# First grid cell's convolution on TensorE: both strip units computed together with 32-row matmuls

A Trainium2 kernel in raw Bass, reviewed for correctness before it was run.

## The reference

~~~python
import numpy as np
import jax
import jax.numpy as jnp
def _softmax(x, axis=-1):
    return jax.nn.softmax(x, axis=axis)
def _gelu(x):
    return jax.nn.gelu(x, approximate=True)
def _silu(x):
    return jax.nn.silu(x)
def _sigmoid(x):
    return jax.nn.sigmoid(x)
def _layernorm(x, axis=-1, eps=1e-05):
    m = jnp.mean(x, axis=axis, keepdims=True)
    v = jnp.var(x, axis=axis, keepdims=True)
    return (x - m) / jnp.sqrt(v + eps)
def _scatter_add(tgt, idx, src, axis=0):
    return tgt.at[idx].add(src)
def _segment_sum(src, seg, n):
    return jax.ops.segment_sum(src, seg, n)
kernel_name = 'mk_conv_preact_d4_conv_nchw16_r2_c6fa05'
def setup_inputs(seed: int=0):
    np.random.seed(seed)
    _w = jnp.asarray
    def _rec_inputs():
        import jax
        import jax.numpy as jnp
        _gk = jax.random.key(seed)
        x = -0.0002023 + 1 * jax.random.normal(jax.random.fold_in(_gk, 1), (8, 16, 112, 112), jnp.float32)
        return x
    x = _rec_inputs()
    def _L0_conv_setup():
        import jax, jax.numpy as jnp
        import numpy as np
        P = 4
        NH = 16
        HD = 1
        C = NH * HD
        def _rel_indices(p):
            coords = np.stack(np.meshgrid(np.arange(p), np.arange(p), indexing='ij')).reshape(2, -1)
            rel = coords[:, :, None] - coords[:, None, :] + (p - 1)
            return rel
        _REL_IDX = _rel_indices(P)
        key = jax.random.key(seed)
        ks = jax.random.split(key, 6)
        B, H, W = (8, 112, 112)
        x = jax.random.normal(ks[0], (B, C, H, W), dtype=jnp.float32)
        w_qkv = jax.random.normal(ks[1], (3 * C, C), dtype=jnp.float32) * 0.1
        w_proj = jax.random.normal(ks[2], (C, C), dtype=jnp.float32) * 0.1
        b_proj = jax.random.normal(ks[3], (C,), dtype=jnp.float32) * 0.02
        rel_pos_h = jax.random.normal(ks[4], (2 * P - 1, HD), dtype=jnp.float32) * 0.02
        rel_pos_w = jax.random.normal(ks[5], (2 * P - 1, HD), dtype=jnp.float32) * 0.02
        return {'x': x, 'w_qkv': w_qkv, 'w_proj': w_proj, 'b_proj': b_proj, 'rel_pos_h': rel_pos_h, 'rel_pos_w': rel_pos_w}
    _L0_conv_all = _L0_conv_setup()
    _L0_conv_in = {k: v for k, v in _L0_conv_all.items() if k in ('w_qkv', 'w_proj', 'b_proj', 'rel_pos_h', 'rel_pos_w')}
    del _L0_conv_all
    def _L1_conv_setup():
        import jax, jax.numpy as jnp
        import numpy as np
        from jax import lax
        C_OUT, C_IN, KH, KW = (16, 16, 3, 3)
        STRIDE = (1, 1)
        PADDING = ((1, 1), (1, 1))
        DILATION = (1, 1)
        key = jax.random.key(seed)
        kx, kw = jax.random.split(key)
        x = jax.random.normal(kx, (8, C_IN, 256, 256), dtype=jnp.float32)
        weight = jax.random.normal(kw, (C_OUT, C_IN * KH * KW), dtype=jnp.float32) * 0.1
        return {'x': x, 'weight': weight}
    _L1_conv_all = _L1_conv_setup()
    _L1_conv_in = {k: v for k, v in _L1_conv_all.items() if k in ('weight',)}
    del _L1_conv_all
    def _L2_conv_setup():
        import jax, jax.numpy as jnp
        import numpy as np
        from jax import lax
        NUM_COLS = 4
        NUM_ROWS = 4
        C = 16
        K = 3
        B, H, Wd = (8, 64, 64)
        W_SCALE = 0.05
        def _cell(w, bias, ins):
            if len(ins) < 3:
                pad_shape = (ins[0].shape[0], (3 - len(ins)) * C) + ins[0].shape[2:]
                ins = ins + [jnp.zeros(pad_shape, dtype=ins[0].dtype)]
            x = jnp.concatenate(ins, axis=1)
            y = lax.conv_general_dilated(x, w, window_strides=(1, 1), padding='SAME', dimension_numbers=('NCHW', 'OIHW', 'NCHW'))
            y = jax.nn.relu(y + bias[None, :, None, None])
            right, up, down = jnp.split(y, 3, axis=1)
            return (right, up, down)
        key = jax.random.key(seed)
        k1, k2 = jax.random.split(key, 2)
        x = jax.random.normal(k1, (B, C, H, Wd), dtype=jnp.float32)
        W = jax.random.normal(k2, (NUM_COLS, NUM_ROWS, 3 * C, 3 * C, K, K), dtype=jnp.float32) * W_SCALE
        b = jnp.zeros((NUM_COLS, NUM_ROWS, 3 * C), dtype=jnp.float32)
        return {'input_tensor': x, 'W': W, 'b': b}
    _L2_conv_all = _L2_conv_setup()
    _L2_conv_in = {k: v for k, v in _L2_conv_all.items() if k in ('W', 'b')}
    del _L2_conv_all
    def _L3_conv_setup():
        import jax, jax.numpy as jnp
        from jax import lax
        import numpy as np
        ACTBIT = 8
        B, CIN, COUT, H, W, K = (32, 16, 16, 128, 128, 3)
        key = jax.random.key(seed)
        k1, k2, k3, k4 = jax.random.split(key, 4)
        x = jax.random.normal(k1, (B, CIN, H, W), dtype=jnp.float32)
        weight_int8 = jnp.round(jnp.clip(jax.random.normal(k2, (COUT, CIN, K, K)) * 40.0, -127.0, 127.0)).astype(jnp.float32)
        delta = jax.random.randint(k3, (COUT,), -8, -4).astype(jnp.float32)
        scale_weight = jnp.exp2(delta).astype(jnp.float32)
        bias = jax.random.normal(k4, (COUT,), dtype=jnp.float32)
        return {'x': x, 'weight_int8': weight_int8, 'scale_weight': scale_weight, 'bias': bias}
    _L3_conv_all = _L3_conv_setup()
    _L3_conv_in = {k: v for k, v in _L3_conv_all.items() if k in ('weight_int8', 'scale_weight', 'bias')}
    del _L3_conv_all
    return {'x': x, 'L0_conv_w_qkv': _L0_conv_in['w_qkv'], 'L0_conv_w_proj': _L0_conv_in['w_proj'], 'L0_conv_b_proj': _L0_conv_in['b_proj'], 'L0_conv_rel_pos_h': _L0_conv_in['rel_pos_h'], 'L0_conv_rel_pos_w': _L0_conv_in['rel_pos_w'], 'L1_conv_weight': _L1_conv_in['weight'], 'L2_conv_W': _L2_conv_in['W'], 'L2_conv_b': _L2_conv_in['b'], 'L3_conv_weight_int8': _L3_conv_in['weight_int8'], 'L3_conv_scale_weight': _L3_conv_in['scale_weight'], 'L3_conv_bias': _L3_conv_in['bias']}
def reference(x, L0_conv_w_qkv, L0_conv_w_proj, L0_conv_b_proj, L0_conv_rel_pos_h, L0_conv_rel_pos_w, L1_conv_weight, L2_conv_W, L2_conv_b, L3_conv_weight_int8, L3_conv_scale_weight, L3_conv_bias):
    import jax
    import jax.numpy as jnp
    def _L0_conv_ref(x, w_qkv, w_proj, b_proj, rel_pos_h, rel_pos_w):
        import jax, jax.numpy as jnp
        import numpy as np
        P = 4
        NH = 16
        HD = 1
        C = NH * HD
        def _rel_indices(p):
            coords = np.stack(np.meshgrid(np.arange(p), np.arange(p), indexing='ij')).reshape(2, -1)
            rel = coords[:, :, None] - coords[:, None, :] + (p - 1)
            return rel
        _REL_IDX = _rel_indices(P)
        B, Cc, H, W = x.shape
        hp, wp = (H // P, W // P)
        scale = HD ** (-0.5)
        qkv = jnp.einsum('bchw,oc->bohw', x, w_qkv)
        qkv = qkv.reshape(B, 3, NH, HD, H, W).transpose(1, 0, 2, 4, 5, 3)
        qkv = qkv.reshape(3, B, NH, hp, P, wp, P, HD).transpose(0, 1, 2, 3, 5, 4, 6, 7)
        qkv = qkv.reshape(3, B, NH, hp * wp, P * P, HD)
        q, k, v = (qkv[0], qkv[1], qkv[2])
        attn = jnp.einsum('bhnpd,bhnqd->bhnpq', q, k) * scale
        bias = (rel_pos_h[_REL_IDX[0]] + rel_pos_w[_REL_IDX[1]]).reshape(P * P, P * P)
        attn = jax.nn.softmax(attn + bias, axis=-1)
        out = jnp.einsum('bhnpq,bhnqd->bhnpd', attn, v)
        out = out.reshape(B, NH, hp, wp, P, P, HD).transpose(0, 1, 2, 4, 3, 5, 6)
        out = out.reshape(B, NH * HD, H, W)
        out = jnp.einsum('bchw,oc->bohw', out, w_proj) + b_proj[None, :, None, None]
        return out
    def _L1_conv_ref(x, weight):
        import jax, jax.numpy as jnp
        import numpy as np
        from jax import lax
        C_OUT, C_IN, KH, KW = (16, 16, 3, 3)
        STRIDE = (1, 1)
        PADDING = ((1, 1), (1, 1))
        DILATION = (1, 1)
        w = weight.reshape(C_OUT, C_IN, KH, KW)
        out = lax.conv_general_dilated(x, w, window_strides=STRIDE, padding=PADDING, rhs_dilation=DILATION, dimension_numbers=('NCHW', 'OIHW', 'NCHW'), feature_group_count=1)
        return out
    def _L2_conv_ref(input_tensor, W, b):
        import jax, jax.numpy as jnp
        import numpy as np
        from jax import lax
        NUM_COLS = 4
        NUM_ROWS = 4
        C = 16
        K = 3
        B, H, Wd = (8, 64, 64)
        W_SCALE = 0.05
        def _cell(w, bias, ins):
            if len(ins) < 3:
                pad_shape = (ins[0].shape[0], (3 - len(ins)) * C) + ins[0].shape[2:]
                ins = ins + [jnp.zeros(pad_shape, dtype=ins[0].dtype)]
            x = jnp.concatenate(ins, axis=1)
            y = lax.conv_general_dilated(x, w, window_strides=(1, 1), padding='SAME', dimension_numbers=('NCHW', 'OIHW', 'NCHW'))
            y = jax.nn.relu(y + bias[None, :, None, None])
            right, up, down = jnp.split(y, 3, axis=1)
            return (right, up, down)
        outs = [None] * NUM_ROWS
        for col in range(NUM_COLS):
            for row in range(NUM_ROWS):
                if col == 0:
                    ins = [input_tensor] if row == 0 else [outs[row - 1][-1]]
                elif row == 0:
                    ins = [outs[row][0], outs[row + 1][1]]
                elif row == NUM_ROWS - 1:
                    ins = [outs[row][0], outs[row - 1][-1]]
                else:
                    ins = [outs[row][0], outs[row + 1][1], outs[row - 1][-1]]
                outs[row] = _cell(W[col, row], b[col, row], ins)
        return outs[-1][0]
    def _L3_conv_ref(x, weight_int8, scale_weight, bias):
        import jax, jax.numpy as jnp
        from jax import lax
        import numpy as np
        ACTBIT = 8
        B, CIN, COUT, H, W, K = (32, 16, 16, 128, 128, 3)
        n = 2.0 ** (ACTBIT - 1) - 1.0
        x_cl = jnp.transpose(x, (0, 2, 3, 1))
        scale_input = jnp.max(jnp.abs(x_cl)) / 2.0 ** (ACTBIT - 1)
        x_q = jnp.round(jnp.clip(x_cl / scale_input, -n, n))
        w_hwio = jnp.transpose(weight_int8, (2, 3, 1, 0))
        acc = lax.conv_general_dilated(x_q, w_hwio, window_strides=(1, 1), padding=((1, 1), (1, 1)), dimension_numbers=('NHWC', 'HWIO', 'NHWC'))
        out = acc * (scale_input * scale_weight) + bias
        return jnp.transpose(out, (0, 3, 1, 2))
    def _gn(v, G=8, eps=1e-05):
        B_, C_, H_, W_ = v.shape
        g = v.reshape(B_, G, C_ // G, H_, W_)
        m = jnp.mean(g, axis=(2, 3, 4), keepdims=True)
        s = jnp.var(g, axis=(2, 3, 4), keepdims=True)
        return ((g - m) / jnp.sqrt(s + eps)).reshape(v.shape)
    def _ln_c(v, eps=1e-06):
        m = jnp.mean(v, axis=1, keepdims=True)
        s = jnp.var(v, axis=1, keepdims=True)
        return (v - m) / jnp.sqrt(s + eps)
    def _ln_t(v, eps=1e-05):
        m = jnp.mean(v, axis=-1, keepdims=True)
        s = jnp.var(v, axis=-1, keepdims=True)
        return (v - m) / jnp.sqrt(s + eps)
    def _to_tokens(v):
        B_, C_, H_, W_ = v.shape
        return v.reshape(B_, C_, H_ * W_).transpose(0, 2, 1)
    def _from_tokens(t, like):
        B_, C_, H_, W_ = like.shape
        return t.transpose(0, 2, 1).reshape(B_, C_, H_, W_)
    x = x + _L0_conv_ref(_gn(x), L0_conv_w_qkv, L0_conv_w_proj, L0_conv_b_proj, L0_conv_rel_pos_h, L0_conv_rel_pos_w)
    x = x + _L1_conv_ref(_gn(x), L1_conv_weight)
    x = x + _L2_conv_ref(_gn(x), L2_conv_W, L2_conv_b)
    x = x + _L3_conv_ref(_gn(x), L3_conv_weight_int8, L3_conv_scale_weight, L3_conv_bias)
    return x
_drawn_inputs = setup_inputs
def setup_inputs(seed=0):
    import zlib
    import numpy as np
    out = dict(_drawn_inputs(seed))
    spreads = {'L2_conv_b': (0.0, 0.1)}
    factors = {'L0_conv_b_proj': 3.65,
     'L0_conv_rel_pos_h': 42.839,
     'L0_conv_rel_pos_w': 64.0,
     'L2_conv_W': 3.127,
     'L3_conv_bias': 4.187}
    for name, (base, spread) in spreads.items():
        noise = np.random.default_rng([zlib.crc32(name.encode()), seed]).standard_normal(out[name].shape)
        drawn = base * np.exp(spread * noise) if base else spread * noise
        out[name] = jnp.asarray(drawn.astype(out[name].dtype))
    for name, factor in factors.items():
        out[name] = (out[name] * factor).astype(out[name].dtype)
    return out
~~~

## The kernel before

This version passed the check below.

Parts that the change does not touch are left out, as marked.

~~~python
import numpy as np
import concourse.bass as bass
from concourse import mybir
from contextlib import ExitStack
FP32 = mybir.dt.float32
BF16 = mybir.dt.bfloat16
ALU = mybir.AluOpType
ACT = mybir.ActivationFunctionType
AX = mybir.AxisListType
B, CH, H, W = 8, 16, 112, 112
PW = 4
WPX = PW * PW
BLK = 8
BROWS = H // 4
XW = W // 2
BP = BLK * CH
WROWS = BROWS // PW
CHUNK = PW * XW
NWIN = XW // PW
SUBS = 2
SW = NWIN // SUBS
NSUB = WROWS * SUBS
G = H // 2
HG = G // 2
XP = W + 2
EPS = 1e-5
COLS, ROWS = 4, 4
RIGHT, UP, DOWN = 0, 1, 2
NQ = 4
QG = G // NQ
QX = W // NQ
QN = QG * QX
# ... lines 33 to 40 left out
CELLS = [(c, r) for c in range(COLS) for r in range(ROWS)]
LAST = (COLS - 1, ROWS - 1)
HALF_OF = {(0, 0): 1, (0, 1): 0, (0, 2): 1, (1, 0): 2, (1, 1): 0, (2, 0): 1, (2, 1): 0, (3, 0): 1, (3, 1): 0}
INPUT = ("input", 2)
# ... lines 45 to 50 left out
def in_places(col, row):
# ... lines 52 to 54 left out
    return got + ([out_place(col, row - 1, DOWN)] if has_single(col, row) else [])
def single_place(col, row):
    return in_places(col, row)[-1]
def strips_of(col, row, u):
    return (u, u + 2) if has_single(col, row) else (2 * u, 2 * u + 1)
BODY = [((3, 0), 1), ((2, 2), 1), ((3, 1), 1), ((2, 3), 1), ((0, 0), 0), ((3, 2), 1), ((0, 1), 0), ((3, 3), 1),
        ((0, 2), 0), ((1, 0), 0), ((0, 3), 0), ((1, 1), 0), ((1, 2), 0), ((2, 0), 0), ((1, 3), 0), ((2, 1), 0)]
EARLY_BODY = [x for x in BODY if not x[1]]
LATE_BODY = [x for x in BODY if x[1]]
def units_of(body):
    return [(cell, o, u) for cell, late in body for o in cell_outs(*cell) for u in range(2)]
UNITS_F, UNITS, UNITS_L = units_of(EARLY_BODY), units_of(BODY), units_of(LATE_BODY)
NF, NB, NL = len(UNITS_F), len(UNITS), len(UNITS_L)
NS = NF + (B - 1) * NB + NL
def body_of(m):
    return (EARLY_BODY if m < 0 else LATE_BODY if m == B - 1 else BODY) if isinstance(m, int) else BODY
def units_in(m):
    return units_of(body_of(m))
def unit_base(m):
    return 0 if isinstance(m, int) and m < 0 else m * NB + NF
def n_dmas(key):
    return 2 if key[0] == "pair" else 6
# ... lines 77 to 93 left out
HALOS = count_halos()
def halo_values(m, what):
    if isinstance(m, int):
        return [(key, 16 * v) for key, v in HALOS[m, what]]
    got = []
# ... lines 99 to 103 left out
PE_FIRST = {0: [("qkv", 0, 0), ("conv1", 0, 0), ("conv1", 1, 0), ("mean2", 0, 0), ("var2", 0, 0), ("qkv", 1, 0)],
# ... lines 105 to 110 left out
PE_MID = {2: [("qkv", 1, 0)], 7: [("proj", 0, 0), ("qkv", 2, 0)], 12: [("proj", 1, 0), ("qkv", 3, 0)],
# ... lines 112 to 115 left out
PE_BEFORE = {2: [("qkv", 1, 0)], 7: [("proj", 0, 0), ("qkv", 2, 0)], 12: [("proj", 1, 0), ("qkv", 3, 0)],
# ... lines 117 to 120 left out
ACT_FIRST = {0: [("qkv", 0, 0), ("exp", 0, 0), ("qkv", 1, 0), ("exp", 1, 0)], 3: [("exp", 2, 0)],
# ... lines 122 to 125 left out
ACT_MID = {2: [("qkv", 1, 0), ("exp", 1, 0)], 5: [("exp", 2, 0)], 7: [("qkv", 2, 0), ("exp", 3, 0)],
# ... lines 127 to 130 left out
ACT_BEFORE = {2: [("qkv", 1, 0), ("exp", 1, 0)], 5: [("exp", 2, 0)], 7: [("qkv", 2, 0), ("exp", 3, 0)],
# ... lines 132 to 134 left out
SP_FIRST = {1: [("xb", 1), ("input", 0)], 30: [("xa", 2)], 44: [("conv1", 1)], 47: [("xb", 2)],
            49: [("input", 1)]}
SP_MID = {35: [("x3", -1)], 48: [("xa", 2)], 63: [("conv1", 1)], 66: [("xb", 2)], 67: [("input", 1)]}
SP_BEFORE = {35: [("x3", -1)], 62: [("conv1", 1)], 67: [("input", 1)]}
SP_LATE = {35: [("x3", -1)]}
SP_LAST = {NL - 4: [("last", 0)]}
SHARED_FIRST, SHARED_MID, SHARED_LATE, SHARED_LAST = [], [(0, 0), (0, 1), (0, 2), (0, 3)], [(0, 0), (0, 1), (0, 2), (0, 3)], [(3, 0), (2, 2), (3, 1), (2, 3), (3, 2)]
def shared_in(m):
    return {-1: SHARED_FIRST, B - 2: SHARED_LATE, B - 1: SHARED_LAST}.get(m, SHARED_MID) if isinstance(m, int) else SHARED_MID
def n_shared(m, end):
    return sum(cell in shared_in(m) for cell, _, _ in units_in(m)[:end])
def vec_value(m, k):
    ahead, per = n_shared(-1, NF), sum(cell in SHARED_MID for cell, _, _ in UNITS)
    if not isinstance(m, int):
        return m * per + ahead + n_shared(m, k + 1)
    if m < 0:
        return n_shared(m, k + 1)
    return ahead + min(m, B - 2) * per + (n_shared(B - 2, NB) if m == B - 1 else 0) + n_shared(m, k + 1)
def sides(m, first, mid, before, late={}, last={}):
    return {-1: first, B - 3: before, B - 2: late, B - 1: last}.get(m, mid) if isinstance(m, int) else mid
W_PAIR, W_SINGLE, _n = {}, {}, 0
for _c in CELLS:
    for _o in cell_outs(*_c):
        for _has, _at in ((has_pair, W_PAIR), (has_single, W_SINGLE)):
            if _has(*_c):
                _at[_c, _o] = _n
                _n += 3 * 32
W_ALL = _n
def conv_block(nc, x, wqkv, wproj, bproj, rel_bias, w1, wc, bc, w3, sw3, b3, g_all, ident, out):
    ctx = ExitStack()
    with ctx:
        def sb(name, shape, dt=FP32):
            return ctx.enter_context(nc.sbuf_tensor(name, shape, dt))
        def sem(name):
            return ctx.enter_context(nc.semaphore(name))
        x3_dram = nc.dram_tensor("x3_scratch", [B, 128, QG * W], FP32, kind="Internal").ap()
        prm_dram = nc.dram_tensor("prm_scratch", [2, B * 2 * CH], FP32, kind="Internal").ap()
        amax_dram = nc.dram_tensor("amax_scratch", [128], FP32, kind="Internal").ap()
        P = [sb(f"pair{r}", [128, G, XP]) for r in range(ROWS)]
        S = [sb(f"half{k}", [128, HG, XP]) for k in range(3)]
        X2 = sb("stream2", [128, QG, W])
        X1 = sb("stream1", [128, QG, W])
        w_all = sb("w_cells", [128, W_ALL])
        w_c1 = sb("w_conv1", [128, 3 * 32])
        b_cell = sb("b_cells", [128, 3 * len(CELLS)])
# ... lines 180 to 185 left out
        XA = sb("x_block", [BP, BROWS * XW])
        XB = sb("stream0", [128, QG, W])
        QKV = sb("qkv", [BP, 2, 3, CHUNK])
        E = sb("scores", [BP, 2, SW, WPX * WPX])
# ... lines 190 to 211 left out
        conv_ps = ctx.enter_context(nc.psum_tensor("conv_banks", [128, 4, 512], FP32))
        side_ps = ctx.enter_context(nc.psum_tensor("side_banks", [128, 3, 512], FP32))
        stat_ps = ctx.enter_context(nc.psum_tensor("stat_bank", [128, 512], FP32))
        relw = E[:, 0, 0, :]
        def stat(k):
            return stat_ps[:, CHUNK + 16 * k:CHUNK + 16 * (k + 1)]
        proj_ps = stat_ps[:, 0:CHUNK]
        E_LEN = SW * WPX * WPX
        spare = P[1][:].rearrange("p g x -> p (g x)")
        first_E = [E[:, 0], E[:, 1]] + [
            spare[0:BP, h * E_LEN:(h + 1) * E_LEN].rearrange("p (w a) -> p w a", w=SW) for h in range(2)]
        eye = spare[0:BP, 2 * E_LEN:2 * E_LEN + BP]
        def row_max(m):
            return m[:].unsqueeze(2).to_broadcast([BP, SW * WPX, WPX])
        def first_sum(kind, j):
            return conv_ps[0:BP, 2 * (kind == "num") + j % 2, 0:SW * WPX]
        flat = [t[:].rearrange("p g x -> p (g x)") for t in (*P, *S)]
        XF = [flat[t][:, 0:G * W] for t in range(2)]
        VF = flat[2]
        Q = [flat[3].bitcast(BF16)[:, t * G * XP:(t + 1) * G * XP].rearrange("p (g x) -> p g x", g=G)
             for t in range(2)]
        QH = [flat[4 + t].bitcast(BF16).rearrange("p (g x) -> p g x", g=G) for t in range(2)]
        w3f = w_all[:, 0:6 * 128]
        w3b = w_all[:, 6 * 128:9 * 128].bitcast(BF16)
        amaxF = w_all[:, 9 * 128:10 * 128]
        consts_in = sem("consts_in")
        zeroed = sem("zeroed")
        half_set = sem("half_set")
        relb_ready = sem("relb_ready")
        x_in = sem("x_in")
        xb_in = sem("xb_in")
        w_in = sem("w_in")
        conv_done = sem("conv_done")
        relu_done = sem("relu_done")
        vec_relu_done = sem("vec_relu_done")
        added = sem("added")
        finished = sem("finished")
        conv1_done = sem("conv1_done")
        added1 = sem("added1")
        moved = sem("moved")
        side_chain = sem("side_chain")
        conv1_chain = sem("conv1_chain")
        main_chain = sem("main_chain")
        held = sem("held")
        sp_held = sem("sp_held")
        pe_held = sem("pe_held")
        norm_sems = [{n: sem(f"{n}{k}") for n in ("meanvar_ready", "mean_done", "spread_ready",
                                                  "var_done", "base_ready", "rstd_done", "norm_ready")}
                     for k in range(4)]
        xn_ready = sem("xn_ready")
        qkv_done = sem("qkv_done")
        qkv_ready = sem("qkv_ready")
        scores_ready = sem("scores_ready")
        exp_done = sem("exp_done")
        att_ready = sem("att_ready")
        first_chain = sem("first_chain")
        first_max_ready = sem("first_max_ready")
        first_den_done = sem("first_den_done")
        first_weighted = sem("first_weighted")
        first_num_done = sem("first_num_done")
        proj_done = sem("proj_done")
        x1_ready = sem("x1_ready")
        c_ready = sem("c_ready")
        x3_stored = sem("x3_stored")
        halo = {("pair", r, g): sem(f"halo_{r}_{g}") for r in range(ROWS) for g in range(2)}
        halo[INPUT] = sem("halo_input")
        halo |= {("half", k): sem(f"halo_half{k}") for k in range(3)}
        amax_ready = sem("amax_ready")
        prm_out = sem("prm_out")
        prm_in = sem("prm_in")
        amax_in = sem("amax_in")
        xf_in = [sem(f"xf_in{t}") for t in range(2)]
        w3_in = sem("w3_in")
        w3_ready = sem("w3_ready")
        q_zeroed = sem("q_zeroed")
        last_chain = sem("last_chain")
        scales_ready = sem("scales_ready")
        v_ready = sem("v_ready")
        q_ready = sem("q_ready")
        q_halo = [[sem(f"q_halo{t}{h}") for h in range(2)] for t in range(2)]
        conv3_done = sem("conv3_done")
        scaled = sem("scaled")
        summed = sem("summed")
        out_stored = sem("out_stored")
        def wait_halos(eng, m, what, kinds=("pair", "half", "input")):
            for key, value in halo_values(m, what):
                if key[0] in kinds:
                    eng.wait_ge(halo[key], value)
        def unit_banks(k):
            return 2 * (k % 2)
        def unit_operands(k, cell, o, u, quarters):
            n = unit_banks(k)
# ... lines 304 to 306 left out
            for q in quarters:
                at = slice(32 * q, 32 * q + 32)
                cols = slice(1 + QX * q, 1 + QX * (q + 1))
                b_ap = b_cell[at, bias:bias + 1]
                if key[0] == "half" and far:
                    for h in range(2):
                        yield (S[key[1]][64 * h:64 * h + 32, QG * u:QG * (u + 1), cols],
                               conv_ps[at, n + h, 0:QN].rearrange("p (g j) -> p g j", j=QX), b_ap)
                    continue
                if key[0] == "half":
                    dst = S[key[1]][64 * u:64 * u + 32, :, cols].rearrange("p (b g) j -> p b g j", b=2)
                else:
                    own = P[key[1]][32 * key[2]:32 * key[2] + 32, :, cols]
                    if far:
                        dst = own.rearrange("p (b g) j -> p b g j", b=2)[:, :, QG * u:QG * (u + 1), :]
                    else:
                        dst = own[:, HG * u:HG * (u + 1), :].rearrange("p (b g) j -> p b g j", b=2)
                yield dst, conv_ps[at, n:n + 2, 0:QN].rearrange("p b (g j) -> p b g j", j=QX), b_ap
        def send_half(eng, key):
            T, s = S[key[1]], halo[key]
            for at in (0, 64):
                eng.dma_start(T[at + 32:at + 48, 1:HG], T[at + 16:at + 32, 0:HG - 1]).then_inc(s, 16)
                eng.dma_start(T[at + 48:at + 64, 0:HG - 1], T[at:at + 16, 1:HG]).then_inc(s, 16)
            eng.dma_start(T[96:112, 0], T[16:32, HG - 1]).then_inc(s, 16)
            eng.dma_start(T[48:64, HG - 1], T[64:80, 0]).then_inc(s, 16)
        block = ctx.enter_context(nc.Block())
        @block.sync
        def _(sp):
            def load_x(i):
                if not (isinstance(i, int) and i == 0):
                    sp.wait_ge(xn_ready, i * WROWS)
                for h in range(2):
                    for g in range(NQ):
                        at = 64 * h + 16 * g
                        sp.dma_start(XA[at:at + 16].rearrange("p (y w) -> p y w", w=XW),
                                     x[i][:, BROWS * g:BROWS * (g + 1), XW * h:XW * (h + 1)]).then_inc(x_in, 16)
            def load_xb(i):
                if not (isinstance(i, int) and i == 0):
                    sp.wait_ge(added1, i * NQ)
                for q in range(NQ):
                    for r in range(2):
                        at = 32 * q + 16 * r
                        sp.dma_start(XB[at:at + 16], x[i].rearrange("c (q g r) w -> q r c g w", q=NQ, r=2)[q, r]
                                     ).then_inc(xb_in, 16)
            def send_pair(key):
                T, own, s = P[key[1]], 32 * key[2], halo[key]
                at = 64 + own
                sp.dma_start(T[at:at + 16, 1:G], T[own + 16:own + 32, 0:G - 1]).then_inc(s, 16)
                sp.dma_start(T[at + 16:at + 32, 0:G - 1], T[own:own + 16, 1:G]).then_inc(s, 16)
            def send_input(i, which):
                sp.wait_ge(c_ready, i * 2 * NQ + (which + 1) * NQ)
                send_half(sp, INPUT)
            def side_step(m, kind, d):
# ... lines 360 to 370 left out
                elif kind == "last":
                    sp.wait_ge(conv_done, NS - 4)
                    sp.sem_inc(sp_held, 1)
                    sp.wait_ge(x3_stored, (B - 1) * 16)
                    load_last(0, 0, 4)
# ... lines 376 to 384 left out
            def body(m):
                for k, (cell, o, u) in enumerate(units_in(m)):
                    for kind, d in sides(m, SP_FIRST, SP_MID, SP_BEFORE, SP_LATE, SP_LAST).get(k, []):
                        side_step(m, kind, d)
                    if u == 1 and cell != LAST:
                        sp.wait_ge(relu_done, unit_base(m) + k + 1)
                        if cell in shared_in(m):
                            sp.sem_inc(sp_held, 1)
                            sp.wait_ge(vec_relu_done, vec_value(m, k))
                        key = out_place(*cell, o)
                        send_half(sp, key) if key[0] == "half" else send_pair(key)
            load_x(0)
            for dst, src in ((ga[:], g_all), (wq_sb[:], wqkv), (relb[:], rel_bias[0].partition_broadcast(BP)),
# ... lines 398 to 400 left out
                sp.dma_start(dst, src).then_inc(consts_in, 16)
            sp.dma_start(w_all[:], wc).then_inc(w_in, 16)
            load_xb(0)
            load_x(1)
# ... lines 405 to 411 left out
            body(B - 1)
            sp.wait_ge(conv_done, NS)
            sp.dma_start(w3f, w3).then_inc(w3_in, 16)
            store_x3(B - 1)
# ... lines 416 to 450 left out
        def _(pool):
# ... lines 452 to 468 left out
            for T in (P[0], P[2], P[3], *S, P[1]):
                rows = T.shape[1]
                if T is P[1]:
                    pool.wait_ge(first_num_done, NSUB)
                n = clear(T[:, :, 0:XP:XP - 1], zeroed, n)
                for at, g in (((32, 0), (96, rows - 1)) if rows == HG else
                              ((64, 0), (96, 0), (64, rows - 1), (96, rows - 1))):
                    n = clear(T[at:at + 32, g, 1:XP - 1], zeroed, n)
            pool.wait_ge(zeroed, n)
            assert n == N_ZERO
# ... lines 479 to 497 left out
        def _(act):
            def side_step(m, kind, k):
                i = m + 2
                if kind == "qkv":
                    act.wait_ge(qkv_done, i * WROWS + k + 1)
                    if isinstance(m, int) and m == -2:
                        act.wait_ge(first_weighted, SUBS * max(k - 1, 0))
                    else:
# ... lines 506 to 508 left out
                else:
                    act.wait_ge(scores_ready, i * NSUB + k + 1)
                    e = first_E[k % 4] if isinstance(m, int) and m == -2 else E[:, k % 2]
                    nc.scalar.activation(e, e, ACT.Exp).then_inc(exp_done, 1)
            def empty(m, k, cell, o, u):
                act.wait_ge(conv_done, unit_base(m) + k + (2 if cell == LAST and u == 0 else 1))
                if (cell, o, u) == ((0, 3), RIGHT, 0) and not (isinstance(m, int) and m < 0):
                    act.wait_ge(added, m + 1)
                if cell == LAST:
                    n = unit_banks(k)
                    bias = 3 * CELLS.index(cell) + o
                    dst = P[3][:, 1:1 + QG, 1 + 2 * QX * u:1 + 2 * QX * (u + 1)].rearrange("p g (b j) -> p b g j", j=QX)
                    src = conv_ps[:, n:n + 2, 0:QN].rearrange("p b (g j) -> p b g j", j=QX)
                    nc.scalar.activation(dst, src, ACT.Relu, bias=b_cell[:, bias:bias + 1]).then_inc(relu_done, 1)
                    return
                for dst, src, b_ap in unit_operands(k, cell, o, u, range(2 if cell in shared_in(m) else NQ)):
                    done = nc.scalar.activation(dst, src, ACT.Relu, bias=b_ap)
                done.then_inc(relu_done, 1)
            def body(m):
                for k, (cell, o, u) in enumerate(units_in(m)):
                    for kind, j, d in sides(m, ACT_FIRST, ACT_MID, ACT_BEFORE).get(k, []):
                        side_step(m + d, kind, j)
# ... lines 531 to 553 left out
            for s in range(28):
                act.wait_ge(conv3_done, s + 1)
                ps = conv_ps[:, s % 4, 0:4 * W]
                nc.scalar.activation(ps, ps, ACT.Identity, bias=swF[:, 1:2], scale=scF[:, 6:7]).then_inc(scaled, 1)
        @block.tensor
        def _(pe):
            def mean_step(i, k, mv, gmat, p, n=1):
                s = norm_sems[k]
                pe.wait_ge(s["meanvar_ready"], i + 1)
                nc.tensor.matmul(stat(k)[0:p, 0:n], gmat, mv[:, 0:n], start=True, stop=True).then_inc(s["mean_done"], 1)
            def var_step(i, k, mv, gmat, p, n=1):
                s = norm_sems[k]
                pe.wait_ge(s["spread_ready"], i + 1)
                nc.tensor.matmul(stat(k)[0:p, 0:2 * n], gmat, mv[:, 0:2 * n], start=True, stop=True
                                 ).then_inc(s["var_done"], 1)
            def conv1(i, attending, half):
# ... lines 570 to 572 left out
                else:
                    pe.wait_ge(added1, i * NQ + 1)
                pe.sem_inc(pe_held, 1)
                a, b = 2 * half, 2 * half + 1
                for xs in ((a, b), (b, a)):
                    for kx in range(3):
                        for s in range(NQ):
                            at = slice(64 * (s // 2), 64 * (s // 2) + 64)
                            xq = xs[s // 2]
                            rhs = S[INPUT[1]][at, QG * (s % 2):QG * (s % 2 + 1), QX * xq + kx:QX * (xq + 1) + kx]
                            done = nc.tensor.matmul(side_ps[32 * s:32 * s + 32, xq % 3, 0:QN],
                                                    w_c1[at, 32 * kx:32 * kx + 32], rhs, start=kx == 0, stop=kx == 2)
                done.then_inc(conv1_done, 1)
            def side_step(m, kind, k):
                i = m + 2
                if kind == "mean0":
                    if not (isinstance(i, int) and i == 0):
                        pe.wait_ge(norm_sems[1]["spread_ready"], i)
                        pe.sem_inc(pe_held, 1)
                    mean_step(i, 0, mv0, ga[:], BP)
                elif kind == "var0":
                    if not (isinstance(i, int) and i == 0):
                        pe.wait_ge(norm_sems[1]["base_ready"], i)
                        pe.sem_inc(pe_held, 1)
                    var_step(i, 0, mv0, ga[:], BP)
                elif kind == "mean1":
# ... lines 599 to 605 left out
                elif kind == "conv1":
                    conv1(m + 1, 0 if isinstance(m, int) and m == B - 2 else 1, k)
                elif kind == "qkv":
                    pe.wait_ge(xn_ready, i * WROWS + k + 1)
                    pe.wait_ge(qkv_ready, i * WROWS + k)
                    if k and not (isinstance(m, int) and m == -2):
                        pe.wait_ge(added1, (m + 2) * NQ)
                    rhs = att[:, k % 3, :].rearrange("p (i w j) -> p w i j", i=PW, j=PW)
                    for o in range(3):
                        done = nc.tensor.matmul(side_ps[0:BP, o, 0:CHUNK], wq_sb[:, o, :], rhs, start=True, stop=True)
                    done.then_inc(qkv_done, 1)
                else:
                    pe.wait_ge(att_ready, i * NSUB + SUBS * (k + 1))
                    if not (isinstance(i, int) and i == 0 and k == 0):
                        pe.wait_ge(x1_ready, i * WROWS + k)
                    rhs = att[:, k % 3].rearrange("p (w g r j) -> p r g w j", g=2, r=2, j=PW)
                    for h in range(2):
                        dst = proj_ps.rearrange("p (g x) -> p g x", g=2)[:, :, XW * h:XW * (h + 1)]
                        for r in range(2):
                            done = nc.tensor.matmul(dst, wp_sb[:, h, r], rhs[:, r], start=r == 0, stop=r == 1)
                    done.then_inc(proj_done, 1)
            def conv_unit(m, k, cell, o, u, first):
                row = cell[1]
                n = unit_banks(k)
                if first:
                    wait_halos(pe, m, cell, ("pair",))
                if not (isinstance(m, int) and m < 0 and k < 2):
                    pe.wait_ge(relu_done, unit_base(m) + k - 1)
                    if k >= 2 and units_in(m)[k - 2][0] in shared_in(m):
                        pe.wait_ge(vec_relu_done, vec_value(m, k - 2))
                if cell == LAST:
                    for kx in range(3):
                        w = w_all[:, W_PAIR[cell, o] + 32 * kx:W_PAIR[cell, o] + 32 * kx + 32]
                        for b in range(2):
                            at = QX * (2 * u + b) + kx
                            for s in range(NQ):
                                done = nc.tensor.matmul(conv_ps[32 * s:32 * s + 32, n + b, 0:QN], w,
                                                        P[row][:, QG * s:QG * (s + 1), at:at + QX],
                                                        start=kx == 0, stop=kx == 2)
                    return done
                strips = strips_of(*cell, u)
                single = has_single(*cell)
                for kx in range(3) if has_pair(*cell) else []:
                    w = w_all[:, W_PAIR[cell, o] + 32 * kx:W_PAIR[cell, o] + 32 * kx + 32]
                    for b, s in enumerate(strips):
                        for q in range(NQ):
                            done = nc.tensor.matmul(conv_ps[32 * q:32 * q + 32, n + b, 0:QN], w,
                                                    P[row][:, QG * s:QG * (s + 1), QX * q + kx:QX * (q + 1) + kx],
                                                    start=kx == 0, stop=kx == 2 and not single)
                if single and first:
                    wait_halos(pe, m, cell, ("half",))
                if single and (first or not has_pair(*cell)):
                    pe.sem_inc(pe_held, 1)
                T = S[single_place(*cell)[1]] if single else None
                for kx in range(3) if single else []:
                    at = W_SINGLE[cell, o] + 32 * kx
                    for q in range(NQ):
                        for h in range(2):
                            rows = slice(64 * h, 64 * h + 64)
                            done = nc.tensor.matmul(conv_ps[32 * q:32 * q + 32, n + h, 0:QN], w_all[rows, at:at + 32],
                                                    T[rows, QG * u:QG * (u + 1), QX * q + kx:QX * (q + 1) + kx],
                                                    start=kx == 0 and not has_pair(*cell), stop=kx == 2)
                return done
            def body(m):
                seen = None
                for k, (cell, o, u) in enumerate(units_in(m)):
                    for kind, j, d in sides(m, PE_FIRST, PE_MID, PE_BEFORE).get(k, []):
                        side_step(m + d, kind, j)
                    if cell == (0, 0) and cell != seen:
                        wait_halos(pe, m, "input")
                    conv_unit(m, k, cell, o, u, cell != seen).then_inc(conv_done, 1)
                    seen = cell
            pe.wait_ge(consts_in, N_CONST * 16)
            def first_sums(kind, j, done_sem):
                e = first_E[j % 4].rearrange("p w (a b) -> p (w a) b", b=WPX)
                for b in range(WPX):
                    done = nc.tensor.matmul(first_sum(kind, j), eye, e[:, :, b], start=b == 0, stop=b == WPX - 1)
                done.then_inc(done_sem, 1)
            side_step(-2, "mean0", 0)
            side_step(-2, "var0", 0)
            side_step(-2, "qkv", 0)
            def first_den(j):
                pe.wait_ge(exp_done, j + 1)
                if j >= 2:
                    pe.wait_ge(att_ready, j - 1)
                first_sums("den", j, first_den_done)
            side_step(-2, "qkv", 1)
            first_den(0)
            for j in range(NSUB):
                if j % SUBS == 1 and j > SUBS:
                    side_step(-2, "proj", (j - 3) // SUBS)
                if j % SUBS == 1 and (j + 3) // SUBS < WROWS:
                    side_step(-2, "qkv", (j + 3) // SUBS)
                if j + 1 < NSUB:
                    first_den(j + 1)
                pe.wait_ge(first_weighted, j + 1)
                if j >= 2:
                    pe.wait_ge(att_ready, j - 1)
                first_sums("num", j, first_num_done)
            side_step(-2, "proj", WROWS - 1)
            side_step(-2, "mean1", 0)
            side_step(-2, "var1", 0)
            side_step(-1, "mean0", 0)
            side_step(-1, "var0", 0)
            pe.wait_ge(zeroed, N_ZERO)
            pe.wait_ge(w_in, 16)
            body(-1)
            with pe.Fori(0, B - 3) as m:
                body(m)
            body(B - 3)
            body(B - 2)
            body(B - 1)
            flat3 = all3[:].rearrange("p k b -> p (k b)")
            mean_step(0, 3, flat3, ga[:], 128, B)
            var_step(0, 3, flat3, ga[:], 128, B)
            pe.wait_ge(w3_ready, 1)
            pe.wait_ge(q_zeroed, N_QZERO)
            pe.wait_ge(relu_done, NS)
            for s in range(28):
                t, g = s // 14, 4 * (s % 14)
# ... lines 726 to 729 left out
                for q in range(6):
                    T, dx = (Q, QH)[q // 3][t], q % 3
                    done = nc.tensor.matmul(conv_ps[:, s % 4, 0:4 * W], w3b[:, q * 128:(q + 1) * 128],
                                            T[:, g:g + 4, dx:dx + W], start=q == 0, stop=q == 5)
                done.then_inc(conv3_done, 1)
        @block.vector
        def _(dve):
            class Chain:
# ... lines 738 to 746 left out
                def hold(self):
                    self.wait()
                    dve.sem_inc(held, 1)
                def end(self):
                    assert self.n == self.per, self.n
# ... lines 752 to 776 left out
            def norm(i, k, ch, mv, dev, nm, n=1):
                centre(i, k, ch, mv, dev, n)
                spread(i, k, ch, nm, n)
            def block_stats(k, rows, st, mv, ch):
                for c in range(NQ):
                    ch.inc(nc.vector.bn_stats(st[:, c, :], rows[:, c * QN:(c + 1) * QN]))
                ch.hold()
                nc.vector.bn_aggr(mv[:], st[:].rearrange("p c k -> p (c k)")).then_inc(norm_sems[k]["meanvar_ready"], 1)
            def normalise_chunk(i, k):
                if k == 0:
                    dve.wait_ge(norm_sems[0]["norm_ready"], i + 1)
                    dve.sem_inc(held, 1)
                dve.wait_ge(proj_done, i * WROWS + max(k - 2, 0))
                nc.vector.tensor_scalar(att[:, k % 3], XA[:, k * CHUNK:(k + 1) * CHUNK], nm0[:, 2:3], nm0[:, 3:4],
                                        ALU.mult, ALU.add).then_inc(xn_ready, 1)
            def normalise_stream(n, nm, i, last_read=None):
                X = (XB, X1)[n - 1]
                dve.wait_ge(norm_sems[n]["norm_ready"], i + 1)
                if n == 1 and last_read is not None:
                    dve.sem_inc(held, 1)
                    dve.wait_ge(conv_done, last_read)
                for q in range(NQ):
                    at = slice(32 * q, 32 * q + 32)
                    h, lo = q // 2, QG * (q % 2)
                    nc.vector.tensor_scalar(S[INPUT[1]][64 * h:64 * h + 32, lo:lo + QG, 1:W + 1], X[at], nm[at, 2:3],
                                            nm[at, 3:4], ALU.mult, ALU.add).then_inc(c_ready, 1)
            def empty(m, cells):
                for k, (cell, o, u) in enumerate(units_in(m)):
                    if cell not in cells:
                        continue
                    dve.wait_ge(conv_done, unit_base(m) + k + 1)
                    for dst, src, b_ap in unit_operands(k, cell, o, u, range(2, NQ)):
                        done = nc.vector.tensor_scalar(dst, src, b_ap, 0.0, ALU.add, ALU.max)
                    done.then_inc(vec_relu_done, 1)
            def products(i, j, ch, e):
                k, s = divmod(j, SUBS)
# ... lines 813 to 847 left out
            def residual(i, k):
                dve.wait_ge(proj_done, i * WROWS + k + 1)
                if k == 0:
                    dve.sem_inc(held, 1)
                    dve.wait_ge(xb_in, (i + 1) * N_LOAD * 16)
                rows = XB[:].rearrange("p g w -> p (g w)")[:, k * CHUNK:(k + 1) * CHUNK]
                nc.vector.scalar_tensor_tensor(rows, proj_ps, bp_sb[:, 0:1], rows, ALU.add, ALU.add
                                               ).then_inc(x1_ready, 1)
            def stream_stats(ch, X, st):
                rows = X[:].rearrange("p g w -> p (g w)")
                for c in range(NQ):
                    ch.inc(nc.vector.bn_stats(st[:, c, :], rows[:, c * QN:(c + 1) * QN]))
            def first_weigh(j):
                k, s = divmod(j, SUBS)
# ... lines 862 to 927 left out
            def finish(m, i):
                main_.start(i)
                dve.wait_ge(moved, i + 1)
                dve.sem_inc(held, 1)
                dve.wait_ge(relu_done, unit_base(m) + 1 + units_in(m).index((LAST, RIGHT, 1)))
                nc.vector.tensor_tensor(X2[:], P[3][:, 1:1 + QG, 1:W + 1], X2[:], ALU.add).then_inc(added, 1)
                dve.wait_ge(added, i + 1)
                stream_stats(main_, X2, st3)
                rows = X2[:].rearrange("p g w -> p (g w)")
                main_.inc(nc.vector.tensor_reduce(cur3[:, 2:3], rows, AX.X, ALU.max))
                nc.vector.tensor_reduce(cur3[:, 3:4], rows, AX.X, ALU.min).then_inc(finished, 1)
                main_.hold()
                main_.inc(nc.vector.bn_aggr(cur3[:, 0:2], st3[:].rearrange("p c k -> p (c k)")))
# ... lines 941 to 1017 left out
            dve.wait_ge(w3_in, 16)
            dve.wait_ge(conv_done, NS)
            nc.vector.tensor_copy(w3b, w3f).then_inc(w3_ready, 1)
            dve.wait_ge(prm_in, 9 * 16)
# ... lines 1022 to 1041 left out
            for s in range(28):
                t, g = s // 14, 4 * (s % 14)
                xc = XF[t][:, g * W:(g + 4) * W]
                dve.wait_ge(scaled, s + 1)
                nc.vector.tensor_tensor(xc, conv_ps[:, s % 4, 0:4 * W], xc, ALU.add).then_inc(summed, 1)
N_CONST = 11
N_LOAD = 2 * NQ
N_ZERO = 5 * ROWS + 3 * 3
N_QZERO = 8
ROUND = 1.5 * 2.0 ** 23
SIDE_CHAIN = 2 * (NQ + 3) + NSUB * 7
CONV1_CHAIN = NQ + 3
MAIN_CHAIN = NQ + 3
def _stationary(w, out, chans, kx, kind):
    lhs = np.zeros((128, 32), w.dtype)
    for blk in range(8):
# ... lines 1058 to 1065 left out
def _arrays(a):
# ... lines 1067 to 1088 left out
    bc = np.tile(a["L2_conv_b"].reshape(len(CELLS) * 3, CH).T, (8, 1))
# ... lines 1090 to 1102 left out
    g_all = np.tile(same, (BLK, BLK)) / (2 * BLK)
    return {
        "x": x, "wqkv": wqkv, "wproj": wproj, "bproj": np.tile(a["L0_conv_b_proj"], BLK)[:, None],
        "rel_bias": rel, "w1": w1s, "wc": wc, "bc": bc, "w3": w3.reshape(128, -1),
        "sw3": np.tile(a["L3_conv_scale_weight"], 8)[:, None], "b3": np.tile(a["L3_conv_bias"], 8)[:, None],
# ... lines 1108 to 1110 left out
def kernel(**inputs):
# ... lines 1112 to 1117 left out
    args = [nc.dram_tensor(n, v.shape, mybir.dt.from_np(v.dtype), kind="ExternalInput").ap()
            for n, v in arrays.items()]
    args.append(nc.dram_tensor("out_dram", (B, CH, H, W), FP32, kind="ExternalOutput").ap())
# ... lines 1121 to 1124 left out
~~~

## The change

Cell (0, 0) reads only the normalised input, so its two strip units for one output used 64-row matmuls, each of which fills half of the array's row groups. The new `first_cell_units` splits each 64-row contraction into an own-rows part and a halo part, and runs unit 0 and unit 1 side by side on four 32-row tiles that write four different PSUM banks. The parts then swap units, and a new semaphore `part_done` separates the phases so that two row tiles never write one bank together. `conv_done` still rises once per unit, unit 0 first, so the consumers do not change.

~~~diff
--- before.py
+++ after.py
@@ -254,8 +254,9 @@
         main_chain = sem("main_chain")
         held = sem("held")
         sp_held = sem("sp_held")
         pe_held = sem("pe_held")
+        part_done = sem("part_done")
         norm_sems = [{n: sem(f"{n}{k}") for n in ("meanvar_ready", "mean_done", "spread_ready",
                                                   "var_done", "base_ready", "rstd_done", "norm_ready")}
                      for k in range(4)]
         xn_ready = sem("xn_ready")
@@ -665,16 +666,46 @@
                             done = nc.tensor.matmul(conv_ps[32 * q:32 * q + 32, n + h, 0:QN], w_all[rows, at:at + 32],
                                                     T[rows, QG * u:QG * (u + 1), QX * q + kx:QX * (q + 1) + kx],
                                                     start=kx == 0 and not has_pair(*cell), stop=kx == 2)
                 return done
+            def first_cell_units(m, k, o):
+                cell = (0, 0)
+                if not (isinstance(m, int) and m < 0 and k < 2):
+                    pe.wait_ge(relu_done, unit_base(m) + k)
+                    for j in (k - 2, k - 1):
+                        if units_in(m)[j][0] in shared_in(m):
+                            pe.wait_ge(vec_relu_done, vec_value(m, j))
+                pe.sem_inc(pe_held, 1)
+                T = S[single_place(*cell)[1]]
+                for kx in range(3):
+                    at = W_SINGLE[cell, o] + 32 * kx
+                    for phase in range(2):
+                        for part in (1, 0):
+                            u = (phase + part) % 2
+                            for q in range(NQ):
+                                for h in range(2):
+                                    rows = slice(64 * h + 32 * part, 64 * h + 32 * part + 32)
+                                    done = nc.tensor.matmul(
+                                        conv_ps[32 * q:32 * q + 32, 2 * u + h, 0:QN], w_all[rows, at:at + 32],
+                                        T[rows, QG * u:QG * (u + 1), QX * q + kx:QX * (q + 1) + kx],
+                                        start=kx == 0 and phase == 0, stop=kx == 2 and phase == 1)
+                            if kx == 2 and phase == 1:
+                                done.then_inc(conv_done, 1)
+                        if not (kx == 2 and phase == 1):
+                            done.then_inc(part_done, 1)
+                            pe.wait_ge(part_done, (m + 1) * 10 + (5 if o == RIGHT else 0) + 2 * kx + phase + 1)
             def body(m):
                 seen = None
                 for k, (cell, o, u) in enumerate(units_in(m)):
                     for kind, j, d in sides(m, PE_FIRST, PE_MID, PE_BEFORE).get(k, []):
                         side_step(m + d, kind, j)
                     if cell == (0, 0) and cell != seen:
                         wait_halos(pe, m, "input")
-                    conv_unit(m, k, cell, o, u, cell != seen).then_inc(conv_done, 1)
+                    if cell == (0, 0):
+                        if u == 0:
+                            first_cell_units(m, k, o)
+                    else:
+                        conv_unit(m, k, cell, o, u, cell != seen).then_inc(conv_done, 1)
                     seen = cell
             pe.wait_ge(consts_in, N_CONST * 16)
             def first_sums(kind, j, done_sem):
                 e = first_E[j % 4].rearrange("p w (a b) -> p (w a) b", b=WPX)
~~~

## The check

The check is the build for the chip, then a run in the instruction-level simulator with its race detector on. The run must end, and the outputs must be finite and agree with the reference within bounds. The ways it can end:

A. it passes
B. a data race: two accesses to the same memory (SBUF, PSUM or DRAM) that nothing orders, a PSUM bank conflict among them
C. a semaphore race: a wait that different increments can meet, or an increment or clear that is not ordered with a wait and can change what the wait sees
D. deadlock or hang: instructions wait on each other for ever, whether the build finds the cycle, the simulator stops, or the run times out
E. NaN or inf turns up in an output or on the way
F. wrong values: finite, but they differ from the reference by more than the check allows
G. a read of memory that was never written or still holds another tile's data, or an access out of bounds
H. the build refuses the kernel: no space, an operand or instruction that the hardware rules do not allow, or a check of the builder such as low-precision accumulation
I. the chip stops the program with an error

## The review, before the run

**Coverage of the sum.** `u = (phase + part) % 2` gives phase 0: part 0→u 0, part 1→u 1, and phase 1: part 1→u 0, part 0→u 1. For each `kx`, each unit receives both 32-row parts of each half. The weight rows and data rows use the same slice, so the old K=64 product is split exactly in two. `start` is set only at kx 0, phase 0 and `stop` only at kx 2, phase 1. Each bank × quadrant holds one group, so no `start` clears another group's written bits. Only the order of the fp32 additions changes.

**Banks.** The code writes `2 * u + h`; the readers use `unit_banks(k) = 2 * (k % 2)`. Every output adds two units, so u = 0 always falls on even k: 0 and 2 in EARLY_BODY, 14 and 16 in BODY by counting the outputs that later cells use. The banks match.

**Row tiles against each other.** Within a phase, rows 0, 64, 32 and 96 write banks 0, 1, 2 and 3. Across phases the row tile of a bank changes. The Trainium skill's PSUM page says that two row tiles writing one bank × quadrant together collide. Each of the five changes inside a call is fenced by `pe.wait_ge(part_done, ...)` on the phase's last matmul. The TensorE page states that matmuls complete in program order, so that increment covers the phase. The old kernel already relied on this for its 64-row tiles.

**`part_done` counts.** There are five increments per call and two calls per trip. The offsets `2 * kx + phase + 1` run from 1 to 5, and the base is `(m + 1) * 10`. m = -1 starts at 0; m = 0 to 4 in the `Fori`, then 5 and 6, continue without a gap; m = 7 runs LATE_BODY, which lacks (0, 0). Every increment is awaited before the next. `5 if o == RIGHT else 0` needs DOWN to come before RIGHT in `cell_outs`, which is not shown. DOWN first fits, since (0, 1) needs it soonest. The reverse order would hang on the first call.

**PSUM reuse.** The call overwrites the banks of units k-2 and k-1. `relu_done >= unit_base(m) + k` means all units up to k-1 are emptied by ScalarE, and the loop over `(k - 2, k - 1)` adds VectorE's share. At k = 16 both are (0, 0), which is in SHARED_MID. At m = -1, k = 0 the skip is the old one. The next unit's `conv_unit` wait still covers banks 0 and 1.

**`conv_done`.** In the last phase part 1 (u 0) increments first and part 0 (u 1) second. The units therefore finish in the order consumers count. While u 0 is read from banks 0 and 1, the remaining matmuls write banks 2 and 3.

**Deadlock.** Side steps at the odd k of this cell now run after both units. The call at 16 needs ScalarE through unit 15. A cycle would need ScalarE's work up to 15, or VectorE's share of units 14 and 15, to depend on TensorE's step at 17. The visible tables pair each qkv on the same k and place exp later, so this looks safe, though part of the tables is hidden.

**Input halos.** `wait_halos(pe, m, "input")` still precedes the call. The dropped "pair" and "half" waits do not apply to a cell fed only by INPUT.

**Operand rules.** 32-row operands starting at 96 are new as matmul inputs. The TensorE page lists 96 as a valid row position, and outputs at 96 were already used.

**Least trust.** Elsewhere, each wait directly ahead of row-tiled matmuls is followed by `pe.sem_inc(pe_held, 1)`; the `part_done` waits are not. If such a wait bound only the first matmul of the next phase, the tiles at rows 96, 0 and 64 would be unordered against the previous phase, and the two `conv_done` increments could be doubted too. In-order issue on TensorE closes this.

Chances: A 0.69, B 0.10, C 0.04, D 0.07, E 0.01, F 0.03, G 0.01, H 0.04, I 0.01.

Forecast: A

## The result

The version passed the check.

## An earlier try

An earlier version of this change failed with a data race:

~~~text
PsumBankConflict: PSUM bank conflict (core 0): PE WRITE(conv_banks) and the earlier PE WRITE(conv_banks) both use PSUM bank 0, partitions 0-31, and nothing orders them: the earlier instruction is PE instruction #568 and engine PE is only synchronized with PE instructions through #556. PSUM collision: two Tensor Engine matmuls from different row tiles (stationary operands at SBUF partitions 0 and 32, tiling mode 32x32) write the same PSUM bank quadrant (partitions 0-31 and 0-31) without ordering. The PE array runs different row tiles of one tiling mode concurrently; on trn2 this is NRT error 1004 (PSUM_COLLISION) at 4 or more fp32 columns per matmul and silently wrong sums at 1-2 columns. Order the two with a semaphore wait, or put them on different banks. (neuron-cc's scheduler fences such pairs, in a pass concourse does not run; Tile serializes the accesses to each PSUM bank.)
Prior Instruction I-3680 :  PE Matmult out=[dt.float32@conv_banks_set:[[2048, 32], [1, 392]]] in=[dt.float32@half2_set:[[3192, 32], [114, 14], [1, 28]], dt.float32@w_cells_set:[[4608, 32], [1, 32]]] start_tensor_calc=True stop_tensor_calc=False tile_size=(32, 32) tile_position=(0, 0) 
[cut]
~~~

From that version to this one:

~~~diff
--- before.py
+++ after.py
@@ -249,18 +249,19 @@
         conv1_done = sem("conv1_done")
         added1 = sem("added1")
         moved = sem("moved")
         side_chain = sem("side_chain")
         conv1_chain = sem("conv1_chain")
         main_chain = sem("main_chain")
         held = sem("held")
         sp_held = sem("sp_held")
         pe_held = sem("pe_held")
+        part_done = sem("part_done")
         norm_sems = [{n: sem(f"{n}{k}") for n in ("meanvar_ready", "mean_done", "spread_ready",
                                                   "var_done", "base_ready", "rstd_done", "norm_ready")}
                      for k in range(4)]
         xn_ready = sem("xn_ready")
         qkv_done = sem("qkv_done")
         qkv_ready = sem("qkv_ready")
         scores_ready = sem("scores_ready")
         exp_done = sem("exp_done")
         att_ready = sem("att_ready")
@@ -683,18 +684,21 @@
                             for q in range(NQ):
                                 for h in range(2):
                                     rows = slice(64 * h + 32 * part, 64 * h + 32 * part + 32)
                                     done = nc.tensor.matmul(
                                         conv_ps[32 * q:32 * q + 32, 2 * u + h, 0:QN], w_all[rows, at:at + 32],
                                         T[rows, QG * u:QG * (u + 1), QX * q + kx:QX * (q + 1) + kx],
                                         start=kx == 0 and phase == 0, stop=kx == 2 and phase == 1)
                             if kx == 2 and phase == 1:
                                 done.then_inc(conv_done, 1)
+                        if not (kx == 2 and phase == 1):
+                            done.then_inc(part_done, 1)
+                            pe.wait_ge(part_done, (m + 1) * 10 + (5 if o == RIGHT else 0) + 2 * kx + phase + 1)
             def body(m):
                 seen = None
                 for k, (cell, o, u) in enumerate(units_in(m)):
                     for kind, j, d in sides(m, PE_FIRST, PE_MID, PE_BEFORE).get(k, []):
                         side_step(m + d, kind, j)
                     if cell == (0, 0) and cell != seen:
                         wait_halos(pe, m, "input")
                     if cell == (0, 0):
                         if u == 0:
~~~

## Which parts matter

Each of these was run through the same check:

- the change without its part at lines 676 to 676 (from `conv_unit(m, k, cell, o, u, cell != seen).then_inc(conv_done, 1)`) of the kernel before: passed the check

## Why

**What decides.** The earlier try differed from this version only in `part_done`: the semaphore, its increment and its wait. It failed with a PSUM bank conflict, and this version passed. Ordering between the row tiles is therefore the part the result turns on.

**Where the conflict came from.** Call the pair (part, half) a row tile at partition `64 * h + 32 * part`. It writes bank `2 * u + h`, with `u = (phase + part) % 2`.

- Phase 0: rows 32 → bank 2, rows 96 → bank 3, rows 0 → bank 0, rows 64 → bank 1.
- Phase 1: rows 32 → bank 0, rows 96 → bank 1, rows 0 → bank 2, rows 64 → bank 3.

Within a phase no bank has two row tiles. Each phase change gives every bank a different row tile.

The tool message names this swap: row tiles at partitions 0 and 32, bank 0, partitions 0-31. Its prior instruction has `start_tensor_calc=True` and `tile_position=(0, 0)`. That is `kx` 0, phase 0, `part` 0. The later write is therefore phase 1, `part` 1. Both writers are on TensorE, but program order alone does not satisfy the detector.

**What orders the two now.** `done.then_inc(part_done, 1)` sits on the last matmul of a phase. `pe.wait_ge(part_done, ...)` follows before any matmul of the next phase. Six phases make five changes, and each of the five has a wait.

The sixth swap lies between the calls for the two outputs of the cell. The next call starts with `pe.wait_ge(relu_done, unit_base(m) + k)`. ScalarE raises `relu_done` only after waiting on `conv_done` for those units, so the matmuls of the first call are behind it.

**The count.** Ten increments per trip match `(m + 1) * 10`, starting at 0 for `m` = -1. Each wait needs exactly the increments issued so far. With a base of `m * 10` each wait would name a value ten lower than the increments issued so far, so it would not cover the phase just issued (not run).

`5 if o == RIGHT else 0` holds only if the other output comes first. `cell_outs` is left out, but the reverse order would wait for 6 after one increment on the first call. The run ended, so the order fits.

**The sums.** `start=kx == 0 and phase == 0` is true once per bank and quadrant. `start=kx == 0` alone would begin the group again in phase 1 and discard the phase 0 part (not run).

**The consumers.** In the last phase `part` 1 is u 0 and increments `conv_done` first. Its banks 0 and 1 can be read while TensorE writes banks 2 and 3. Iterating parts as `(0, 1)` would signal unit 1 first under unit 0's count (not run).

**Reuse of all four banks.** One call overwrites the banks of units k-2 and k-1. That is why it waits for `relu_done` one higher than `conv_unit` does, and for VectorE's share of both units. Keeping the old `k - 1` would have freed only one pair of banks (not run).

**What is not settled.** The run that kept the old line 676 never calls `first_cell_units`. Its pass shows only that the added definitions are harmless. No run removes a single one of the five waits, so each one's need is read from the code. No run shows whether the change saves time.

## On a chip

The fence puts one increment on the last matmul of a phase and takes it to cover all four row tiles; the Trainium skill's page on TensorE reports that matmuls of concurrent tiles completed in program order in its traces, and nothing shown tests this kernel on a chip. Whether the 32-row tiles gain more than the five waits per call cost is likewise shown by nothing here.

## The review in hindsight

The forecast was right. What decided it was listing the bank of each row tile, seeing that "Across phases the row tile of a bank changes", and matching the five changes against five counted waits. The earlier try failed at exactly that swap without the waits.

The review also marked the unseen order of `cell_outs` as an assumption and said what the reverse would do. The ended run closes that.

Two small gaps: the banks it lists for rows 0, 64, 32 and 96 are those of phase 0 alone (phase 1 has them the other way round), and it speaks of "the five changes inside a call" and does not say that the row tile of each bank swaps once more between the two calls. Its paragraph on PSUM reuse names the `relu_done` wait that orders this, but only as protection for the readers. The doubt about a missing `pe_held` increment after the `part_done` waits did not come true in the simulator.

## What to carry to other kernels

When a contraction is split into row tiles, write down for each phase which row tile writes which PSUM bank and quadrant. Wherever a bank and quadrant change their row tile within one tiling mode, require, between the two matmuls, a semaphore wait for the earlier one's completion or an explicit drain: the earlier try shows that order on the same engine is not enough. Count the changes at the edges too, between loop passes and between calls, and check that some wait or drain covers each of them.
